# A change to a kernel

A Trainium2 kernel in raw Bass. Each change is traced through the code before it is run; then its result is given, and at the end why.

## The inputs

The reference program's inputs, by name, type and shape:

~~~text
x: float32 [4, 2048, 512]
ctx_768: float32 [4, 77, 384]
L0_xattn_W_text: float32 [512, 512]
L0_xattn_b_text: float32 [512]
L0_xattn_W_audio: float32 [384, 512]
L0_xattn_b_audio: float32 [512]
L0_xattn_W_out: float32 [512, 512]
L0_xattn_b_out: float32 [512]
L0_xattn_g1: float32 [512]
L0_xattn_beta1: float32 [512]
L0_xattn_g2: float32 [512]
L0_xattn_beta2: float32 [512]
L0_xattn_g_out: float32 [512]
L0_xattn_beta_out: float32 [512]
~~~

## The kernel

This version passes the check below. Parts that the changes do not touch are left out, as marked.

~~~python
from contextlib import ExitStack
import concourse.bass as bass
from concourse import mybir
F32 = mybir.dt.float32
F32R = mybir.dt.float32r
ALU = mybir.AluOpType
ACT = mybir.ActivationFunctionType
AX_X = mybir.AxisListType.X
P = 128
EPS = 1e-5
def cross_attention(nc, x, ctx, w_text, b_text, w_audio, b_audio, w_out, b_out,
                    g1, beta1, g2, beta2, g_out, beta_out, out):
    B, L, D = x.shape
    _, S, DA = ctx.shape
    H = w_text.shape[1]
    KD, KA, KH = D // P, DA // P, H // P
    SCALE = float(H) ** -0.5
    assert D == H == 4 * P and DA % P == 0 and S < P
    T = 2
    ROWS = T * P
    STEPS = B * L // ROWS
    PER_BATCH = L // ROWS
    BS = B * S
    KEYS = [(at, min(P, BS - at)) for at in range(0, BS, P)]
    SW = S + 3
    LIN, NXBAR = S, S + 1
    YW = D - P
    WIDTH = [YW + SW] + [D - k * P + SW for k in range(1, KD)]
    OFFSET = [0, WIDTH[0] + P] + [WIDTH[0] + P + sum(WIDTH[1:k]) for k in range(2, KD)]
    DIAG0 = WIDTH[0]
    COLS = sum(WIDTH) + P
    SCORE_AT = [OFFSET[k] + WIDTH[k] - SW for k in range(KD)]
    with ExitStack() as stack:
        def sb(name, shape, dt=F32):
            return stack.enter_context(nc.sbuf_tensor(name, shape, dt))
        def sem(name):
            return stack.enter_context(nc.semaphore(name))
        psT = stack.enter_context(nc.psum_tensor("psT", [P, T, 512], F32))
        psA = stack.enter_context(nc.psum_tensor("psA", [P, T, 512], F32))
        psB = stack.enter_context(nc.psum_tensor("psB", [P, 512], F32))
        psE = stack.enter_context(nc.psum_tensor("psE", [P, 512], F32))
        psO = stack.enter_context(nc.psum_tensor("psO", [P, T, 512], F32))
        ident = sb("ident", [P, P])
        proj_hi = sb("proj_hi", [P, B, COLS], F32R)
        proj_lo = sb("proj_lo", [P, B, COLS], F32R)
        val_hi = sb("val_hi", [S, B, H], F32R)
        val_lo = sb("val_lo", [S, B, H], F32R)
        score_c = sb("score_c", [P, B, SW])
        score_d = sb("score_d", [P, B, S])
        gain = sb("gain", [P, H])
        shift = sb("shift", [P, H])
        neg_half = sb("neg_half", [P, 4])
        eps_sum = sb("eps_sum", [P, T])
        xs = sb("xs", [P, B, T, D])
        x_hi = sb("x_hi", [P, 2, T, D], F32R)
        x_lo = sb("x_lo", [P, 2, T, D], F32R)
# ... lines 57 to 67 left out
        prob_lo = sb("prob_lo", [S, 2, T * P], F32R)
        hid = sb("hid", [P, 2, T, H])
        sq_sum = sb("sq_sum", [P, B, T])
        var2 = sb("var2", [P, B, T])
        rstd2 = sb("rstd2", [P, B, T])
        shift2 = sb("shift2", [P, B, T])
# ... lines 74 to 134 stand in the diff
        proj_psum, sc_ready, quad_ready = sem("proj_psum"), sem("sc_ready"), sem("quad_ready")
        var_sum, var_ready, rstd_ready = sem("var_sum"), sem("var_ready"), sem("rstd_ready")
        logits_ready = sem("logits_ready")
        max_ready = sem("max_ready")
        prob_ready = sem("prob_ready")
        inv_ready, probT_psum = sem("inv_ready"), sem("probT_psum")
        prob_hi_ready, prob_lo_ready = sem("prob_hi_ready"), sem("prob_lo_ready")
        mix_psum, hid_ready, sq_ready = sem("mix_psum"), sem("hid_ready"), sem("sq_ready")
        var2_ready, rstd2_ready, shift2_ready = sem("var2_ready"), sem("rstd2_ready"), sem("shift2_ready")
# ... lines 144 to 150 stand in the diff
                    body(b, i, lambda lag: True)
            for b in range(B):
                body(b, STEPS // B, lambda lag, b=b: b - lag < 0)
        def wait_if_positive(eng, s, per, i, const):
            value = per * B * i + const
            if isinstance(i, int) and value <= 0:
                return
            eng.wait_ge(s, value)
# ... lines 159 to 173 stand in the diff
                        sp.dma_start(xs[:, b, t, :], src).then_inc(x_loaded[b][t], 16)
                if live(5):
                    q, j = (b - 5) % B, i + (b - 5) // B
                    wait_if_positive(sp, out_ready, T, i, T * (b - 5) + T)
                    dst = out[q, bass.ds(j * ROWS, ROWS), :].rearrange("(p t) d -> p t d", t=T)
                    sp.dma_start(dst, zs[:, q, :, :]).then_inc(out_stored[q], 16)
# ... lines 180 to 192 left out
        def _(pool):
# ... lines 194 to 202 left out
            for buf in (proj_hi, proj_lo):
                for k in range(KD):
                    at = SCORE_AT[k]
                    nc.gpsimd.memset(f32(buf[:, :, at + S:at + SW]), 0.0).then_inc(pool_own, 1)
            pool.wait_ge(pool_own, 3 + 2 * KD)
            for k in range(KD):
# ... lines 209 to 218 stand in the diff
            nc.gpsimd.tensor_scalar(gain[:], gain[:], float(H) ** 0.5, 0.0, ALU.mult, ALU.add).then_inc(gain_ready, 1)
            pool.wait_ge(gain_ready, 1)
            def body(b, i, live):
# ... lines 222 to 238 left out
                if live(4):
                    q = (b - 4) % B
                    for t in range(T):
                        wait_if_positive(pool, zg_ready, T, i, T * (b - 4) + t + 1)
                        nc.gpsimd.tensor_tensor(zs[:, q, t, :], zs[:, q, t, :], shift[:], ALU.add).then_inc(out_ready, 1)
# ... lines 244 to 304 stand in the diff
                nc.scalar.activation(x_hi[:, b % 2, t, :], psT[:, t, :], ACT.Copy).then_inc(x_hi_ready, 1)
            def square(b, i, t):
# ... lines 307 to 309 left out
                nc.scalar.activation(waste_act[:, t, :], hid[:, (b - 3) % 2, t, :], ACT.Square,
                                     bias=sc[:, q, t, NXBAR:NXBAR + 1],
                                     accum_out=sq_sum[:, q, t:t + 1]).then_inc(sq_ready, 1)
            def body(b, i, live):
# ... lines 314 to 333 left out
                if live(3):
# ... lines 335 to 337 left out
                    if not isinstance(stored, int) or stored > 0:
                        act.wait_ge(out_stored[q], 16 * stored)
# ... lines 340 to 345 stand in the diff
            own = [0]
            def link(ins):
# ... lines 348 to 458 stand in the diff
                                        ALU.subtract).then_inc(x_lo_ready, 1)
            def quadratic(b, i, t, lag):
                q = (b - lag) % B
                wait_if_positive(dve, proj_psum, T, i, T * (b - lag) + t + 1)
                nc.vector.tensor_tensor(sc[:, q, t, :], psA[:, t, YW:YW + SW], score_c[:, q, :], ALU.add).then_inc(sc_ready, 1)
                wait_if_positive(dve, quad_ready, T, i, T * (b - lag - 1) + t + 1)
                nc.vector.tensor_tensor_reduce(out=waste_dve[:, 2 * t, 0:YW], in0=psA[:, t, 0:YW], in1=xs[:, q, t, P:D],
                                               scale=1.0, scalar=0.0, op0=ALU.mult, op1=ALU.add,
                                               accum_out=quad_a[:, q, t:t + 1])
                wait_if_positive(dve, sc_ready, T, i, T * (b - lag) + t + 1)
                nc.vector.tensor_tensor_reduce(out=waste_dve[:, 2 * t + 1, 0:P], in0=psB[:, 0:P], in1=xs[:, q, t, 0:P],
                                               scale=1.0, scalar=sc[:, q, t, LIN:LIN + 1], op0=ALU.mult, op1=ALU.add,
                                               accum_out=quad_b[:, q, t:t + 1]).then_inc(quad_ready, 1)
# ... lines 472 to 477 left out
            def body(b, i, live):
# ... lines 479 to 505 left out
                if live(2):
                    wait_if_positive(dve, prob_hi_ready, 1, i, b - 1)
                    nc.vector.tensor_tensor(prob_lo[:, b % 2, :], psE[0:S, 0:T * P], f32(prob_hi[:, b % 2, :]),
# ... lines 509 to 544 stand in the diff
            pe.wait_ge(beta1_loaded, 16)
# ... lines 546 to 608 stand in the diff
                for n in range(first, first + count):
                    part, w, k = PASSES[n]
                    skip = 0 if k == 0 else (k - 1) * P
                    nc.tensor.matmul(psA[:, t, skip:YW + SW], part[:, par, t, k * P:(k + 1) * P],
                                     w[:, q, OFFSET[k]:OFFSET[k] + WIDTH[k]], start=(n == 0), stop=(n == len(PASSES) - 1))
            def project_diagonal(b, i, t):
                q, par = (b - 1) % B, (b - 1) % 2
                wait_if_positive(pe, quad_ready, T, i, T * (b - 1) + t)
                for n in range(3):
                    part, w, _ = PASSES[n]
                    last = nc.tensor.matmul(psB[:, 0:P], part[:, par, t, 0:P], w[:, q, DIAG0:DIAG0 + P],
# ... lines 620 to 626 stand in the diff
                    project(b, i, 0, 0, len(PASSES))
                    project_diagonal(b, i, 0)
# ... lines 629 to 632 left out
                if live(2):
                    wait_if_positive(pe, prob_ready, T, i, T * (b - 2) + T)
                    wait_if_positive(pe, prob_lo_ready, 1, i, b - 2)
                    for t in range(T):
                        last = nc.tensor.transpose(psE[0:S, t * P:(t + 1) * P], prob[:, b % 2, t, :], ident[:])
                    last.then_inc(probT_psum, 1)
                if live(1):
                    project(b, i, 1, half, len(PASSES) - half)
                    project_diagonal(b, i, 1)
# ... lines 642 to 647 stand in the diff
                            last = nc.tensor.matmul(psO[:, t, :], pr[:, b % 2, t * P:(t + 1) * P], v[:, q, :],
                                                    start=(n == 0), stop=(n == 2))
# ... lines 650 to 670 left out
~~~

## The check

Each version is built for the chip and then run in the instruction-level simulator with its race detector on. The run must end, and the outputs must be finite and agree with the reference within bounds. A version can fail by a data race, a semaphore race, a deadlock, NaN or inf, wrong values, a read of memory that it has not written, or a refusal by the build. The simulator fills memory that was never written with NaN and refuses most reads of bytes that still belong to an earlier tile.

## Change 1, to the kernel above

~~~diff
--- before.py
+++ after.py
@@ -74,61 +74,76 @@
         zs = sb("zs", [P, B, T, H])
         waste_dve = sb("waste_dve", [P, 4, H], mybir.dt.bfloat16)
         waste_act = sb("waste_act", [P, 2, H], mybir.dt.bfloat16)
-        wt = sb("wt", [P, KD, H])
-        wa = sb("wa", [P, KA, H])
-        wo = sb("wo", [P, KH, H])
-        cx = sb("cx", [S, B, DA])
-        cxT = sb("cxT", [P, KA, BS])
-        wtT = sb("wtT", [P, KH, D])
-        wgT = sb("wgT", [P, KH, D])
         vec_rows = sb("vec_rows", [4 * KH, P])
         vec_cols = sb("vec_cols", [P, 4 * KH])
         g1s = sb("g1s", [P, KH])
         bt_rows = sb("bt_rows", [P, H])
         beta1_rows = sb("beta1_rows", [P, H])
         bo_rows = sb("bo_rows", [P, H])
-        btT = sb("btT", [P, KH, P])
+        btT_hi = sb("btT_hi", [P, KH, P], F32R)
+        btT_lo = sb("btT_lo", [P, KH, P], F32R)
         beta1T = sb("beta1T", [P, KH, P])
         sums = sb("sums", [P, 16])
+        osums = sb("osums", [P, KH + 1])
         lin = sb("lin", [P, KD])
+        wa = sb("wa", [P, KA, H])
+        cxT = sb("cxT", [P, KA, BS])
         vT = sb("vT", [P, KH, BS])
-        osums = sb("osums", [P, KH + 1])
+        vT_hi = sb("vT_hi", [P, KH, BS], F32R)
+        vT_lo = sb("vT_lo", [P, KH, BS], F32R)
+        kg_hi = sb("kg_hi", [P, KH, BS], F32R)
+        kg_lo = sb("kg_lo", [P, KH, BS], F32R)
+        wo_hi = sb("wo_hi", [P, KH, H], F32R)
+        wo_lo = sb("wo_lo", [P, KH, H], F32R)
+        kvar = sb("kvar", [P, 4])
+        krstd = sb("krstd", [P, 4])
         room = [zs[:].rearrange("p b t h -> p (b t h)"), hid[:].rearrange("p c t h -> p (c t h)")]
         used = [0, 0]
         def borrow(where, n):
             used[where] += n
             assert used[where] <= room[where].shape[1]
             return room[where][:, used[where] - n:used[where]]
-        vbuf = borrow(0, B * H).rearrange("p (b h) -> p b h", b=B)[0:S]
+        values = borrow(0, B * H)
+        vbuf = values.rearrange("p (b h) -> p b h", b=B)[0:S]
+        cx = values[:, 0:B * DA].rearrange("p (b d) -> p b d", b=B)[0:S]
         kSq = borrow(0, KH * BS).rearrange("p (k n) -> p k n", k=KH)
         kSqSum = borrow(0, BS)
         kT = borrow(1, KH * BS).rearrange("p (k n) -> p k n", k=KH)
         mean_of = borrow(1, P)
         ones = borrow(1, P)
         diag = borrow(1, BS)
-        kvar = sb("kvar", [P, 4])
-        krstd = sb("krstd", [P, 4])
-        wt_loaded, wa_loaded, wo_loaded = sem("wt_loaded"), sem("wa_loaded"), sem("wo_loaded")
+        wt = xs[:, 0:2].rearrange("p b t d -> p (b t) d")
+        wo = xs[:, 2:4].rearrange("p b t d -> p (b t) d")
+        wtT_hi = x_hi[:].rearrange("p c t d -> p (c t) d")
+        wtT_lo = x_lo[:].rearrange("p c t d -> p (c t) d")
+        wt_loaded = [sem(f"wt_loaded{n}") for n in range(2)]
+        wa_loaded, wo_loaded = sem("wa_loaded"), sem("wo_loaded")
         ctx_loaded, vec_loaded = sem("ctx_loaded"), sem("vec_loaded")
         bt_loaded, beta1_loaded, bo_loaded = sem("bt_loaded"), sem("beta1_loaded"), sem("bo_loaded")
-        gs_loaded = sem("gs_loaded")
-        ident_ready, ones_ready = sem("ident_ready"), sem("ones_ready")
+        gs_loaded, t_copied = sem("gs_loaded"), sem("t_copied")
+        ident_ready, ones_ready, gain_ready = sem("ident_ready"), sem("ones_ready"), sem("gain_ready")
         cxT_psum, cxT_ready = sem("cxT_psum"), sem("cxT_ready")
         vec_psum, vec_ready = sem("vec_psum"), sem("vec_ready")
         g1s_ready = sem("g1s_ready")
-        vT_psum, vT_ready = sem("vT_psum"), sem("vT_ready")
-        wc_ready, wtT_psum, wtT_ready, wgT_ready = sem("wc_ready"), sem("wtT_psum"), sem("wtT_ready"), sem("wgT_ready")
-        bc_ready, rowsT_psum, rowsT_ready = sem("bc_ready"), sem("rowsT_psum"), sem("rowsT_ready")
+        vT_psum, vT_ready, vT_hi_ready, vT_lo_ready = sem("vT_psum"), sem("vT_ready"), sem("vT_hi_ready"), sem("vT_lo_ready")
+        wsum_act, wc_ready, wtT_psum = sem("wsum_act"), sem("wc_ready"), sem("wtT_psum")
+        wtT_hi_ready, wtT_lo_ready, lin_ready = sem("wtT_hi_ready"), sem("wtT_lo_ready"), sem("lin_ready")
+        bc_ready, rowsT_psum, rowsT_ready, btT_hi_ready = sem("bc_ready"), sem("rowsT_psum"), sem("rowsT_ready"), sem("btT_hi_ready")
         g_psum, g_hi, g_lo = sem("g_psum"), sem("g_hi"), sem("g_lo")
         mean_psum, kc_ready, ksq_ready, kvar_psum = sem("mean_psum"), sem("kc_ready"), sem("ksq_ready"), sem("kvar_psum")
+        ksqsum_ready, diag_ready, krows_psum = sem("ksqsum_ready"), sem("diag_ready"), sem("krows_psum")
         kvar_ready, krstd_ready, kn_ready, kT_ready = sem("kvar_ready"), sem("krstd_ready"), sem("kn_ready"), sem("kT_ready")
-        gain_ready, ksqsum_ready = sem("gain_ready"), sem("ksqsum_ready")
-        diag_ready, krows_psum = sem("diag_ready"), sem("krows_psum")
-        osums_ready, wo_ready, bo_ready = sem("osums_ready"), sem("wo_ready"), sem("bo_ready")
+        kg_hi_ready, kg_lo_ready = sem("kg_hi_ready"), sem("kg_lo_ready")
+        osums_ready, wo_hi_ready, wo_ready, bo_ready = sem("osums_ready"), sem("wo_hi_ready"), sem("wo_ready"), sem("bo_ready")
         val_psum, val_ready, val_hi_ready, val_lo_ready = sem("val_psum"), sem("val_ready"), sem("val_hi_ready"), sem("val_lo_ready")
         m_psum, m_hi, m_lo, cd_psum, cd_ready = sem("m_psum"), sem("m_hi"), sem("m_lo"), sem("cd_psum"), sem("cd_ready")
-        proj_ready0, extras_ready = sem("proj_ready0"), sem("extras_ready")
+        extras_ready, lin_hi_ready, lin_lo_ready = sem("extras_ready"), sem("lin_hi_ready"), sem("lin_lo_ready")
         dve_own, pool_own, act_own = sem("dve_own"), sem("pool_own"), sem("act_own")
+        W_BANK = (psT[:, 0], psT[:, 1], psO[:, 0], psO[:, 1])
+        V_BANK = (psA[:, 0], psA[:, 1], psB[:], psE[:])
+        VAL_BANK = (psB[:], psE[:], psB[:], psA[:, 1])
+        M_BANK = (psO[:, 0], psO[:, 1], psE[:], psB[:])
+        T_PARTS = [(0, DIAG0, P), (0, 0, YW)] + [(k, OFFSET[k], D - k * P) for k in range(1, KD)]
         x_loaded = [[sem(f"x_loaded{b}{t}") for t in range(T)] for b in range(B)]
         out_stored = [sem(f"out_stored{b}") for b in range(B)]
         xT_psum, x_hi_ready, x_lo_ready = sem("xT_psum"), sem("x_hi_ready"), sem("x_lo_ready")
@@ -144,7 +159,7 @@
         z_ready, zg_ready, out_ready = sem("z_ready"), sem("zg_ready"), sem("out_ready")
         f32 = lambda ap: ap.bitcast(F32)
         def pipeline(eng, body):
-            for b in range(B):
+            for b in range(1, B):
                 body(b, 0, lambda lag, b=b: b - lag >= 0)
             with eng.Fori(1, STEPS // B) as i:
                 for b in range(B):
@@ -159,15 +174,25 @@
         block = stack.enter_context(nc.Block())
         @block.sync
         def _(sp):
-            sp.dma_start(wt[:], w_text.rearrange("(k p) h -> p k h", p=P)).then_inc(wt_loaded, 16)
+            sp.dma_start(cx, ctx.rearrange("b s d -> s b d")).then_inc(ctx_loaded, 16)
+            wt_rows = w_text.rearrange("(k p) h -> p k h", p=P)
+            for n in range(2):
+                sp.dma_start(wt[:, 2 * n:2 * n + 2, :], wt_rows[:, 2 * n:2 * n + 2, :]).then_inc(wt_loaded[n], 16)
             sp.dma_start(wa[:], w_audio.rearrange("(k p) h -> p k h", p=P)).then_inc(wa_loaded, 16)
-            sp.dma_start(wo[:], w_out.rearrange("(k p) h -> p k h", p=P)).then_inc(wo_loaded, 16)
-            for n, row in enumerate((bo_rows,)):
-                sp.dma_start(row[:], b_out.rearrange("(a h) -> a h", a=1).to_broadcast([P, H])).then_inc(bo_loaded, 16)
-            sp.dma_start(gain[:], g_out.rearrange("(a h) -> a h", a=1).to_broadcast([P, H])).then_inc(gs_loaded, 16)
-            sp.dma_start(shift[:], beta_out.rearrange("(a h) -> a h", a=1).to_broadcast([P, H])).then_inc(gs_loaded, 16)
+            sp.dma_start(wo, w_out.rearrange("(k p) h -> p k h", p=P)).then_inc(wo_loaded, 16)
             def body(b, i, live):
                 if live(0):
+                    if isinstance(i, int) and i == 0:
+                        if b == 0:
+                            sp.wait_ge(wtT_psum, KH)
+                            sp.wait_ge(lin_ready, KD)
+                        if b == 2:
+                            for part, (k, at, n) in enumerate(T_PARTS):
+                                for buf, made in ((proj_hi, g_hi), (proj_lo, g_lo)):
+                                    sp.wait_ge(made, part + 1)
+                                    one = f32(buf[:, 0:1, at:at + n])
+                                    sp.dma_start(f32(buf[:, 1:B, at:at + n]), one.to_broadcast([P, B - 1, n])).then_inc(t_copied, 16)
+                            sp.wait_ge(wo_ready, KH)
                     for t in range(T):
                         wait_if_positive(sp, hid_ready, T, i, T * (b - B) + t + 1)
                         src = x[b, bass.ds(i * ROWS, ROWS), :].rearrange("(p t) d -> p t d", t=T)[:, t, :]
@@ -209,10 +234,10 @@
                 at = SCORE_AT[k] + NXBAR
                 nc.gpsimd.memset(f32(proj_hi[:, :, at:at + 1]), -1.0 / D).then_inc(extras_ready, 1)
             pool.wait_ge(osums_ready, 1)
-            nc.gpsimd.tensor_scalar(bo_rows[:], bo_rows[:], osums[:, KH:KH + 1], 0.0, ALU.add, ALU.add).then_inc(bo_ready, 1)
-            pool.wait_ge(pool_own, 3 + 2 * KD)
-            for k in range(KH):
-                nc.gpsimd.tensor_scalar(wo[:, k, :], wo[:, k, :], osums[:, k:k + 1], 0.0, ALU.add, ALU.add).then_inc(wo_ready, 1)
+            nc.gpsimd.tensor_scalar(bo_rows[:], bo_rows[:], 1.0, osums[:, KH:KH + 1], ALU.mult, ALU.add).then_inc(bo_ready, 1)
+            for k in range(KH):
+                pool.wait_ge(vT_hi_ready, k + 1)
+                nc.gpsimd.tensor_tensor(vT_lo[:, k, :], vT[:, k, :], f32(vT_hi[:, k, :]), ALU.subtract).then_inc(vT_lo_ready, 1)
             pool.wait_ge(kvar_ready, 1)
             nc.gpsimd.tensor_tensor(krstd[:, 0:3], kvar[:, 0:3], neg_half[:, 0:3], ALU.pow).then_inc(krstd_ready, 1)
             pool.wait_ge(gs_loaded, 32)
@@ -244,61 +269,80 @@
             pipeline(pool, body)
         @block.scalar
         def _(act):
-            act.dma_start(cx[:], ctx.rearrange("b s d -> s b d")).then_inc(ctx_loaded, 16)
             for n, v in enumerate((g1, g2, beta2, b_audio)):
                 act.dma_start(vec_rows[n * KH:(n + 1) * KH, :], v.rearrange("(k p) -> k p", p=P)).then_inc(vec_loaded, 16)
-            act.dma_start(bt_rows[:], b_text.rearrange("(a h) -> a h", a=1).to_broadcast([P, H])).then_inc(bt_loaded, 16)
-            act.dma_start(beta1_rows[:], beta1.rearrange("(a h) -> a h", a=1).to_broadcast([P, H])).then_inc(beta1_loaded, 16)
+            def load_row(row, v, loaded):
+                act.dma_start(row[:], v.rearrange("(a h) -> a h", a=1).to_broadcast([P, H])).then_inc(loaded, 16)
+            load_row(bt_rows, b_text, bt_loaded)
+            act.wait_ge(ones_ready, 1)
+            nc.scalar.activation(waste_act[:, 0, 0:1], mean_of[:, 0:1], ACT.Exp).then_inc(act_own, 1)
             for k in range(KA):
                 act.wait_ge(cxT_psum, k + 1)
-                nc.scalar.activation(cxT[:, k, :], (psA[:, 0], psA[:, 1], psB)[k][:, 0:BS], ACT.Copy).then_inc(cxT_ready, 1)
+                nc.scalar.activation(cxT[:, k, :], V_BANK[k][:, 0:BS], ACT.Copy).then_inc(cxT_ready, 1)
+            load_row(beta1_rows, beta1, beta1_loaded)
+            load_row(bo_rows, b_out, bo_loaded)
+            load_row(gain, g_out, gs_loaded)
+            load_row(shift, beta_out, gs_loaded)
+            for n, k in enumerate((1, 3)):
+                act.wait_ge(wt_loaded[n], 16)
+                act.wait_ge(act_own, n + 1)
+                nc.scalar.activation(waste_act[:, 0, :], wt[:, k, :], ACT.Copy, scale=-1.0 / H,
+                                     accum_out=sums[:, k:k + 1]).then_inc(act_own, 1)
+                wsum_done = n + 2
+            for k in range(KH):
+                act.wait_ge(wtT_psum, k + 1)
+                nc.scalar.activation(wtT_hi[:, k, :], W_BANK[k], ACT.Copy).then_inc(wtT_hi_ready, 1)
             act.wait_ge(vec_ready, 1)
             for k in range(KH):
                 act.wait_ge(vT_psum, k + 1)
-                nc.scalar.activation(vT[:, k, :], (psT[:, 0], psT[:, 1], psO[:, 0], psO[:, 1])[k][:, 0:BS], ACT.Identity,
+                nc.scalar.activation(vT[:, k, :], V_BANK[k][:, 0:BS], ACT.Identity,
                                      bias=vec_cols[:, 3 * KH + k:3 * KH + k + 1]).then_inc(vT_ready, 1)
             act.wait_ge(wo_loaded, 16)
             act.wait_ge(bo_loaded, 16)
             for k in range(KH + 1):
                 row = wo[:, k, :] if k < KH else bo_rows[:]
-                if k >= 2:
-                    act.wait_ge(act_own, k - 1)
+                act.wait_ge(act_own, wsum_done + max(k - 1, 0))
                 last = nc.scalar.activation(waste_act[:, k % 2, :], row, ACT.Copy, scale=-1.0 / H, accum_out=osums[:, k:k + 1])
                 last.then_inc(act_own if k < KH else osums_ready, 1)
-            act.wait_ge(g1s_ready, 1)
-            for k in range(KH):
-                act.wait_ge(wtT_ready, k + 1)
-                nc.scalar.activation(wgT[:, k, :], wtT[:, k, :], ACT.Copy, scale=g1s[:, k:k + 1]).then_inc(wgT_ready, 1)
+            def t_hi(parts):
+                for k, at, n in parts:
+                    act.wait_ge(g_psum, k + 1)
+                    if k == 0:
+                        skip = 0 if at == DIAG0 else P
+                        nc.scalar.activation(proj_hi[:, 0, at:at + n], W_BANK[k][:, skip:skip + n], ACT.Copy,
+                                             scale=(1.0 if at == DIAG0 else 2.0) / H).then_inc(g_hi, 1)
+                    else:
+                        last = nc.scalar.activation(proj_hi[:, 0, at:at + P], W_BANK[k][:, 0:P], ACT.Copy, scale=1.0 / H)
+                        if n > P:
+                            last = nc.scalar.activation(proj_hi[:, 0, at + P:at + n], W_BANK[k][:, P:n], ACT.Copy, scale=2.0 / H)
+                        last.then_inc(g_hi, 1)
+            t_hi(T_PARTS[0:2])
+            for k in range(KH):
+                act.wait_ge(kc_ready, k + 1)
+                nc.scalar.activation(kSq[:, k, :], kT[:, k, :], ACT.Square).then_inc(ksq_ready, 1)
+            t_hi(T_PARTS[2:])
             act.wait_ge(rowsT_psum, 1)
-            for k in range(KH):
-                nc.scalar.activation(btT[:, k, :], psB[:, k * P:(k + 1) * P], ACT.Copy, scale=g1s[:, k:k + 1])
+            nc.scalar.activation(btT_hi[:], psB[:], ACT.Copy).then_inc(btT_hi_ready, 1)
             act.wait_ge(rowsT_psum, 2)
             nc.scalar.activation(beta1T[:], psE[:], ACT.Copy, scale=SCALE).then_inc(rowsT_ready, 1)
-            for k in range(KH):
-                act.wait_ge(kc_ready, k + 1)
-                nc.scalar.activation(kSq[:, k, :], kT[:, k, :], ACT.Square).then_inc(ksq_ready, 1)
-            for k in range(KD):
-                act.wait_ge(g_psum, k + 1)
-                src = (psA[:, 0], psA[:, 1], psO[:, 0], psO[:, 1])[k]
-                at = DIAG0 if k == 0 else OFFSET[k]
-                last = nc.scalar.activation(proj_hi[:, 0, at:at + P], src[:, 0:P], ACT.Copy, scale=1.0 / H)
-                if k < KD - 1:
-                    n = D - (k + 1) * P
-                    at = 0 if k == 0 else OFFSET[k] + P
-                    last = nc.scalar.activation(proj_hi[:, 0, at:at + n], src[:, P:P + n], ACT.Copy, scale=2.0 / H)
-                last.then_inc(g_hi, 1)
-            for b in range(B):
+            def value_hi(b):
                 act.wait_ge(val_ready, b + 1)
                 nc.scalar.activation(val_hi[:, b, :], vbuf[:, b, :], ACT.Copy).then_inc(val_hi_ready, 1)
             for k in range(KH):
                 act.wait_ge(kn_ready, k + 1)
                 nc.scalar.activation(kT[:, k, :], kT[:, k, :], ACT.Identity,
                                      bias=vec_cols[:, 2 * KH + k:2 * KH + k + 1]).then_inc(kT_ready, 1)
+                if k >= 1:
+                    act.wait_ge(kT_ready, k)
+                    nc.scalar.activation(kg_hi[:, k - 1, :], kT[:, k - 1, :], ACT.Copy, scale=g1s[:, k - 1:k]).then_inc(kg_hi_ready, 1)
+            act.wait_ge(kT_ready, KH)
+            nc.scalar.activation(kg_hi[:, KH - 1, :], kT[:, KH - 1, :], ACT.Copy, scale=g1s[:, KH - 1:KH]).then_inc(kg_hi_ready, 1)
+            for b in range(3):
+                value_hi(b)
             for k in range(KD):
                 act.wait_ge(m_psum, k + 1)
-                src = (psA[:, 0], psA[:, 1], psO[:, 0], psO[:, 1])[k]
                 nc.scalar.activation(proj_hi[:, :, SCORE_AT[k]:SCORE_AT[k] + S],
-                                     src[:, 0:BS].rearrange("p (b s) -> p b s", b=B), ACT.Copy).then_inc(m_hi, 1)
+                                     M_BANK[k][:, 0:BS].rearrange("p (b s) -> p b s", b=B), ACT.Copy).then_inc(m_hi, 1)
             def hi_part(b, i, t):
                 wait_if_positive(act, xT_psum, T, i, T * b + t + 1)
                 wait_if_positive(act, proj_psum, T, i, T * (b - 2) + t + 1)
@@ -340,6 +384,9 @@
                     for t in range(T):
                         nc.scalar.activation(zs[:, q, t, :], hid[:, (b - 3) % 2, t, :], ACT.Identity,
                                              bias=shift2[:, q, t:t + 1], scale=rstd2[:, q, t:t + 1]).then_inc(z_ready, 1)
+            for t in range(T):
+                hi_part(0, 0, t)
+            value_hi(3)
             pipeline(act, body)
         @block.vector
         def _(dve):
@@ -348,111 +395,124 @@
                 own[0] += 1
                 ins.then_inc(dve_own, 1)
                 dve.wait_ge(dve_own, own[0])
-            dve.wait_ge(wt_loaded, 16)
-            link(nc.vector.reduce_sum(sums[:, 0:KD], wt[:], axis=AX_X))
-            link(nc.vector.tensor_scalar(sums[:, 0:KD], sums[:, 0:KD], -1.0 / H, None, ALU.mult))
-            for k in range(KD):
+            for n in range(2):
+                k = 2 * n
+                dve.wait_ge(wt_loaded[n], 16)
+                link(nc.vector.reduce_sum(sums[:, 8 + k:9 + k], wt[:, k, :], axis=AX_X))
+                link(nc.vector.tensor_scalar(sums[:, k:k + 1], sums[:, 8 + k:9 + k], -1.0 / H, None, ALU.mult))
                 nc.vector.tensor_scalar(wt[:, k, :], wt[:, k, :], sums[:, k:k + 1], None, ALU.add).then_inc(wc_ready, 1)
+                dve.wait_ge(act_own, n + 2)
+                nc.vector.tensor_scalar(wt[:, k + 1, :], wt[:, k + 1, :], sums[:, k + 1:k + 2], None, ALU.add).then_inc(wc_ready, 1)
             dve.wait_ge(vec_psum, 1)
             nc.vector.tensor_copy(vec_cols[:], psE[:, 0:4 * KH]).then_inc(vec_ready, 1)
             dve.wait_ge(vec_ready, 1)
             nc.vector.tensor_scalar(g1s[:], vec_cols[:, 0:KH], SCALE, None, ALU.mult).then_inc(g1s_ready, 1)
+            for k in range(KH):
+                dve.wait_ge(wtT_hi_ready, k + 1)
+                nc.vector.tensor_tensor(wtT_lo[:, k, :], W_BANK[k], f32(wtT_hi[:, k, :]), ALU.subtract).then_inc(wtT_lo_ready, 1)
             dve.wait_ge(bt_loaded, 16)
             link(nc.vector.reduce_sum(sums[:, 4:5], bt_rows[:], axis=AX_X))
-            link(nc.vector.tensor_scalar(sums[:, 4:5], sums[:, 4:5], -1.0 / H, None, ALU.mult))
-            nc.vector.tensor_scalar(bt_rows[:], bt_rows[:], sums[:, 4:5], None, ALU.add).then_inc(bc_ready, 1)
-            for k in range(KH):
-                dve.wait_ge(wtT_psum, k + 1)
-                src = (psA[:, 0], psA[:, 1], psO[:, 0], psO[:, 1])[k]
-                if k >= 2:
-                    dve.wait_ge(vT_ready, k + 1)
-                nc.vector.tensor_copy(wtT[:, k, :], src).then_inc(wtT_ready, 1)
+            link(nc.vector.tensor_scalar(sums[:, 5:6], sums[:, 4:5], -1.0 / H, None, ALU.mult))
+            nc.vector.tensor_scalar(bt_rows[:], bt_rows[:], sums[:, 5:6], None, ALU.add).then_inc(bc_ready, 1)
             dve.wait_ge(bc_ready, 1)
             dve.wait_ge(wc_ready, KD)
-            nc.vector.tensor_tensor_reduce(out=waste_dve[:, 3, :], in0=bt_rows[:], in1=bt_rows[:], scale=1.0 / H, scalar=EPS,
-                                           op0=ALU.mult, op1=ALU.add, accum_out=sums[:, 5:6]).then_inc(dve_own, 1)
             for k in range(KD):
-                if k == KD - 1:
-                    dve.wait_ge(dve_own, own[0] + 1)
-                nc.vector.tensor_tensor_reduce(out=waste_dve[:, (k + 3) % 3 if k < 3 else 3, :], in0=wt[:, k, :], in1=bt_rows[:],
-                                               scale=2.0 / H, scalar=0.0,
-                                               op0=ALU.mult, op1=ALU.add, accum_out=lin[:, k:k + 1]).then_inc(dve_own, 1)
-            own[0] += 1 + KD
-            dve.wait_ge(dve_own, own[0])
+                nc.vector.tensor_tensor_reduce(out=waste_dve[:, k, :], in0=wt[:, k, :], in1=bt_rows[:], scale=2.0 / H, scalar=0.0,
+                                               op0=ALU.mult, op1=ALU.add, accum_out=lin[:, k:k + 1]).then_inc(lin_ready, 1)
+            for k in range(KH):
+                dve.wait_ge(vT_ready, k + 1)
+                nc.vector.tensor_copy(vT_hi[:, k, :], vT[:, k, :]).then_inc(vT_hi_ready, 1)
+            dve.wait_ge(lin_ready, KD)
+            nc.vector.tensor_tensor_reduce(out=waste_dve[:, 0, :], in0=bt_rows[:], in1=bt_rows[:], scale=1.0 / H, scalar=EPS,
+                                           op0=ALU.mult, op1=ALU.add, accum_out=sums[:, 6:7]).then_inc(dve_own, 1)
+            own[0] += 1
             dve.wait_ge(extras_ready, 1 + KD)
-            for b in range(B):
-                nc.vector.tensor_copy(score_c[:, b, LIN:LIN + 1], sums[:, 5:6])
             for k in range(KD):
                 at = SCORE_AT[k] + LIN
-                for b in range(B):
-                    last = nc.vector.tensor_copy(proj_hi[:, b, at:at + 1], lin[:, k:k + 1])
-            link(last)
+                nc.vector.tensor_copy(proj_hi[:, :, at], lin[:, k:k + 1].to_broadcast([P, B])).then_inc(lin_hi_ready, 1)
+            dve.wait_ge(dve_own, own[0])
+            nc.vector.tensor_copy(score_c[:, :, LIN], sums[:, 6:7].to_broadcast([P, B]))
+            dve.wait_ge(lin_hi_ready, KD)
             for k in range(KD):
                 at = SCORE_AT[k] + LIN
-                for b in range(B):
-                    last = nc.vector.tensor_tensor(proj_lo[:, b, at:at + 1], lin[:, k:k + 1],
-                                                   f32(proj_hi[:, b, at:at + 1]), ALU.subtract)
+                nc.vector.tensor_tensor(proj_lo[:, :, at], lin[:, k:k + 1].to_broadcast([P, B]),
+                                        f32(proj_hi[:, :, at]), ALU.subtract).then_inc(lin_lo_ready, 1)
+            def t_lo(parts):
+                for part, (k, at, n) in parts:
+                    dve.wait_ge(g_hi, part + 1)
+                    if k == 0:
+                        skip = 0 if at == DIAG0 else P
+                        nc.vector.scalar_tensor_tensor(proj_lo[:, 0, at:at + n], W_BANK[k][:, skip:skip + n],
+                                                       (1.0 if at == DIAG0 else 2.0) / H, f32(proj_hi[:, 0, at:at + n]),
+                                                       ALU.mult, ALU.subtract).then_inc(g_lo, 1)
+                    else:
+                        last = nc.vector.scalar_tensor_tensor(proj_lo[:, 0, at:at + P], W_BANK[k][:, 0:P], 1.0 / H,
+                                                              f32(proj_hi[:, 0, at:at + P]), ALU.mult, ALU.subtract)
+                        if n > P:
+                            last = nc.vector.scalar_tensor_tensor(proj_lo[:, 0, at + P:at + n], W_BANK[k][:, P:n], 2.0 / H,
+                                                                  f32(proj_hi[:, 0, at + P:at + n]), ALU.mult, ALU.subtract)
+                        last.then_inc(g_lo, 1)
+            t_lo(list(enumerate(T_PARTS))[0:2])
             dve.wait_ge(mean_psum, 1)
             for k in range(KH):
-                nc.vector.tensor_tensor(kT[:, k, :], vT[:, k, :], psT[:, 0, 0:BS], ALU.subtract).then_inc(kc_ready, 1)
+                nc.vector.tensor_tensor(kT[:, k, :], vT[:, k, :], psA[:, 0, 0:BS], ALU.subtract).then_inc(kc_ready, 1)
             for k in range(1, KH):
                 dve.wait_ge(ksq_ready, k + 1)
                 if k > 1:
                     dve.wait_ge(ksqsum_ready, k - 1)
                 nc.vector.tensor_tensor(kSqSum, kSq[:, 0, :] if k == 1 else kSqSum, kSq[:, k, :], ALU.add).then_inc(ksqsum_ready, 1)
-            for k in range(KD):
-                dve.wait_ge(g_hi, k + 1)
-                src = (psA[:, 0], psA[:, 1], psO[:, 0], psO[:, 1])[k]
-                at = DIAG0 if k == 0 else OFFSET[k]
-                last = nc.vector.scalar_tensor_tensor(proj_lo[:, 0, at:at + P], src[:, 0:P], 1.0 / H,
-                                                      f32(proj_hi[:, 0, at:at + P]), ALU.mult, ALU.subtract)
-                if k < KD - 1:
-                    n = D - (k + 1) * P
-                    at = 0 if k == 0 else OFFSET[k] + P
-                    last = nc.vector.scalar_tensor_tensor(proj_lo[:, 0, at:at + n], src[:, P:P + n], 2.0 / H,
-                                                          f32(proj_hi[:, 0, at:at + n]), ALU.mult, ALU.subtract)
-                last.then_inc(g_lo, 1)
-            dve.wait_ge(kvar_psum, 1)
             link(nc.vector.memset(kvar[:], 1.0))
-            for n, (at, w) in enumerate(KEYS):
-                last = nc.vector.tensor_scalar(kvar[0:w, n:n + 1], psT[0:w, 1, n:n + 1], EPS, None, ALU.add)
-            last.then_inc(kvar_ready, 1)
+            dve.wait_ge(osums_ready, 1)
+            for k in range(KH):
+                nc.vector.tensor_scalar(wo_hi[:, k, :], wo[:, k, :], osums[:, k:k + 1], None, ALU.add).then_inc(wo_hi_ready, 1)
+                if k == 1:
+                    dve.wait_ge(kvar_psum, 1)
+                    for n, (at, w) in enumerate(KEYS):
+                        last = nc.vector.tensor_scalar(kvar[0:w, n:n + 1], psA[0:w, 1, n:n + 1], EPS, None, ALU.add)
+                    last.then_inc(kvar_ready, 1)
+                if k >= 1:
+                    dve.wait_ge(wo_hi_ready, k)
+                    nc.vector.scalar_tensor_tensor(wo_lo[:, k - 1, :], wo[:, k - 1, :], osums[:, k - 1:k], f32(wo_hi[:, k - 1, :]),
+                                                   ALU.add, ALU.subtract).then_inc(wo_ready, 1)
+            dve.wait_ge(wo_hi_ready, KH)
+            nc.vector.scalar_tensor_tensor(wo_lo[:, KH - 1, :], wo[:, KH - 1, :], osums[:, KH - 1:KH], f32(wo_hi[:, KH - 1, :]),
+                                           ALU.add, ALU.subtract).then_inc(wo_ready, 1)
             dve.wait_ge(krstd_ready, 1)
             for n, (at, w) in enumerate(KEYS):
                 last = nc.vector.tensor_scalar(diag[0:w, at:at + w], ident[0:w, 0:w], krstd[0:w, n:n + 1], None, ALU.mult)
             last.then_inc(diag_ready, 1)
-            for b in range(B):
+            t_lo(list(enumerate(T_PARTS))[2:])
+            dve.wait_ge(btT_hi_ready, 1)
+            nc.vector.tensor_tensor(btT_lo[:], psB[:].rearrange("p (k m) -> p k m", k=KH), f32(btT_hi[:]), ALU.subtract).then_inc(rowsT_ready, 1)
+            dve.wait_ge(krows_psum, 1)
+            for k in range(KH):
+                nc.vector.scalar_tensor_tensor(kT[:, k, :], kT[:, k, :], vec_cols[:, KH + k:KH + k + 1], psA[:, 0, 0:BS],
+                                               ALU.mult, ALU.mult).then_inc(kn_ready, 1)
+            def value(b):
                 dve.wait_ge(val_psum, b + 1)
-                if b == 0:
-                    dve.wait_ge(bo_ready, 1)
-                src = (psB, psE)[b % 2]
-                nc.vector.tensor_tensor(vbuf[:, b, :], src[0:S, :], bo_rows[0:S, :], ALU.add).then_inc(val_ready, 1)
-                if b == 0:
-                    dve.wait_ge(krows_psum, 1)
-                    for k in range(KH):
-                        nc.vector.scalar_tensor_tensor(kT[:, k, :], kT[:, k, :], vec_cols[:, KH + k:KH + k + 1], psT[:, 0, 0:BS],
-                                                       ALU.mult, ALU.mult).then_inc(kn_ready, 1)
-            dve.wait_ge(g_hi, KD)
-            dve.wait_ge(g_lo, KD)
-            for buf in (proj_hi, proj_lo):
-                for at, n in [(0, YW), (DIAG0, P)] + [(OFFSET[k], D - k * P) for k in range(1, KD)]:
-                    for b in range(1, B):
-                        last = nc.vector.tensor_copy(buf[:, b, at:at + n], f32(buf[:, 0, at:at + n]))
-            for b in range(B):
+                nc.vector.tensor_tensor(vbuf[:, b, :], VAL_BANK[b][0:S, :], bo_rows[0:S, :], ALU.add).then_inc(val_ready, 1)
+            def value_lo(b):
                 dve.wait_ge(val_hi_ready, b + 1)
                 nc.vector.tensor_tensor(val_lo[:, b, :], vbuf[:, b, :], f32(val_hi[:, b, :]), ALU.subtract).then_inc(val_lo_ready, 1)
+            dve.wait_ge(bo_ready, 1)
+            value(0)
+            for k in range(KH):
+                dve.wait_ge(kg_hi_ready, k + 1)
+                nc.vector.scalar_tensor_tensor(kg_lo[:, k, :], kT[:, k, :], g1s[:, k:k + 1], f32(kg_hi[:, k, :]),
+                                               ALU.mult, ALU.subtract).then_inc(kg_lo_ready, 1)
+            value(1)
+            value(2)
             dve.wait_ge(cd_psum, 1)
-            nc.vector.tensor_copy(score_c[:, :, 0:S], psT[:, 0, 0:BS].rearrange("p (b s) -> p b s", b=B))
+            nc.vector.tensor_copy(score_d[:], psA[:, 1, 0:BS].rearrange("p (b s) -> p b s", b=B)).then_inc(cd_ready, 1)
             dve.wait_ge(cd_psum, 2)
-            nc.vector.tensor_copy(score_d[:], psT[:, 1, 0:BS].rearrange("p (b s) -> p b s", b=B)).then_inc(cd_ready, 1)
+            nc.vector.tensor_copy(score_c[:, :, 0:S], psA[:, 0, 0:BS].rearrange("p (b s) -> p b s", b=B)).then_inc(cd_ready, 1)
+            for b in range(3):
+                value_lo(b)
             for k in range(KD):
                 dve.wait_ge(m_hi, k + 1)
-                src = (psA[:, 0], psA[:, 1], psO[:, 0], psO[:, 1])[k]
                 dst = slice(SCORE_AT[k], SCORE_AT[k] + S)
-                nc.vector.tensor_tensor(proj_lo[:, :, dst], src[:, 0:BS].rearrange("p (b s) -> p b s", b=B),
+                nc.vector.tensor_tensor(proj_lo[:, :, dst], M_BANK[k][:, 0:BS].rearrange("p (b s) -> p b s", b=B),
                                         f32(proj_hi[:, :, dst]), ALU.subtract).then_inc(m_lo, 1)
-            dve.wait_ge(m_lo, KD)
-            dve.wait_ge(cd_ready, 1)
             def lo_part(b, i, t):
                 wait_if_positive(dve, x_hi_ready, T, i, T * b + t + 1)
                 nc.vector.tensor_tensor(x_lo[:, b % 2, t, :], psT[:, t, :], f32(x_hi[:, b % 2, t, :]),
@@ -509,36 +569,59 @@
                                             ALU.subtract).then_inc(prob_lo_ready, 1)
                 if live(0):
                     lo_part(b, i, 1)
+            lo_part(0, 0, 0)
+            value(3)
+            lo_part(0, 0, 1)
+            value_lo(3)
+            dve.wait_ge(cd_ready, 2)
             pipeline(dve, body)
         @block.tensor
         def _(pe):
+            def parts3(a_hi, a_lo, b_hi, b_lo):
+                return (a_hi, b_hi), (a_hi, b_lo), (a_lo, b_hi)
             pe.wait_ge(ident_ready, 1)
             pe.wait_ge(ctx_loaded, 16)
             for k in range(KA):
                 for b in range(B):
-                    last = nc.tensor.transpose((psA[:, 0], psA[:, 1], psB)[k][:, b * S:(b + 1) * S],
-                                               cx[:, b, k * P:(k + 1) * P], ident[0:S, 0:S])
+                    last = nc.tensor.transpose(V_BANK[k][:, b * S:(b + 1) * S], cx[:, b, k * P:(k + 1) * P], ident[0:S, 0:S])
                 last.then_inc(cxT_psum, 1)
+            for j in range(KD):
+                pe.wait_ge(wc_ready, j + 1)
+                for k in range(KH):
+                    last = nc.tensor.transpose(W_BANK[k][:, j * P:(j + 1) * P], wt[:, j, k * P:(k + 1) * P], ident[:])
+                    if j == KD - 1:
+                        last.then_inc(wtT_psum, 1)
             pe.wait_ge(vec_loaded, 64)
             nc.tensor.transpose(psE[:, 0:4 * KH], vec_rows[:], ident[0:4 * KH, 0:4 * KH]).then_inc(vec_psum, 1)
             pe.wait_ge(wa_loaded, 16)
             pe.wait_ge(cxT_ready, KA)
             for k in range(KH):
-                dst = (psT[:, 0], psT[:, 1], psO[:, 0], psO[:, 1])[k]
+                if k == KH - 1:
+                    pe.wait_ge(vec_ready, 1)
                 for j in range(KA):
-                    last = nc.tensor.matmul(dst[:, 0:BS], wa[:, j, k * P:(k + 1) * P], cxT[:, j, :],
+                    last = nc.tensor.matmul(V_BANK[k][:, 0:BS], wa[:, j, k * P:(k + 1) * P], cxT[:, j, :],
                                             start=(j == 0), stop=(j == KA - 1))
                 last.then_inc(vT_psum, 1)
-            pe.wait_ge(wc_ready, KD)
-            for k in range(KH):
-                if k >= 2:
-                    pe.wait_ge(vT_ready, k + 1)
-                dst = (psA[:, 0], psA[:, 1], psO[:, 0], psO[:, 1])[k]
-                for j in range(KD):
-                    last = nc.tensor.transpose(dst[:, j * P:(j + 1) * P], wt[:, j, k * P:(k + 1) * P], ident[:])
-                last.then_inc(wtT_psum, 1)
+            def gram(k):
+                passes = [(h, a, w) for h in range(KH) for a, w in parts3(wtT_hi, wtT_lo, wtT_hi, wtT_lo)]
+                for n, (h, a, w) in enumerate(passes):
+                    last = nc.tensor.matmul(W_BANK[k][:, 0:D - k * P], a[:, h, k * P:(k + 1) * P], w[:, h, k * P:D],
+                                            start=(n == 0), stop=(n == len(passes) - 1))
+                last.then_inc(g_psum, 1)
+            pe.wait_ge(wtT_lo_ready, KH)
+            gram(0)
+            pe.wait_ge(ones_ready, 2)
+            pe.wait_ge(vT_ready, KH)
+            for k in range(KH):
+                last = nc.tensor.matmul(psA[:, 0, 0:BS], mean_of, vT[:, k, :], start=(k == 0), stop=(k == KH - 1))
+            last.then_inc(mean_psum, 1)
+            for k in range(1, KD):
+                gram(k)
+            pe.wait_ge(ksqsum_ready, KH - 1)
+            for n, (at, w) in enumerate(KEYS):
+                last = nc.tensor.matmul(psA[0:w, 1, n:n + 1], kSqSum[:, at:at + w], mean_of[:, 0:1], start=True, stop=True)
+            last.then_inc(kvar_psum, 1)
             pe.wait_ge(bc_ready, 1)
-            pe.wait_ge(vec_ready, 1)
             for k in range(KH):
                 last = nc.tensor.transpose(psB[:, k * P:(k + 1) * P], bt_rows[:, k * P:(k + 1) * P], ident[:])
             last.then_inc(rowsT_psum, 1)
@@ -546,63 +629,58 @@
             for k in range(KH):
                 last = nc.tensor.transpose(psE[:, k * P:(k + 1) * P], beta1_rows[:, k * P:(k + 1) * P], ident[:])
             last.then_inc(rowsT_psum, 1)
-            pe.wait_ge(ones_ready, 2)
-            pe.wait_ge(vT_ready, KH)
-            for k in range(KH):
-                last = nc.tensor.matmul(psT[:, 0, 0:BS], mean_of, vT[:, k, :], start=(k == 0), stop=(k == KH - 1))
-            last.then_inc(mean_psum, 1)
-            pe.wait_ge(wtT_ready, KH)
+            def values_product(b):
+                if b == 2:
+                    pe.wait_ge(val_ready, 1)
+                passes = [(h, a, w) for h in range(KH) for a, w in parts3(vT_hi, vT_lo, wo_hi, wo_lo)]
+                for n, (h, a, w) in enumerate(passes):
+                    last = nc.tensor.matmul(VAL_BANK[b][0:S, :], a[:, h, b * S:(b + 1) * S], w[:, h, :],
+                                            start=(n == 0), stop=(n == len(passes) - 1))
+                last.then_inc(val_psum, 1)
+            pe.wait_ge(diag_ready, 1)
+            for at, w in KEYS:
+                last = nc.tensor.matmul(psA[:, 0, at:at + w], ones[0:w, :], diag[0:w, at:at + w], start=True, stop=True)
+            last.then_inc(krows_psum, 1)
+            pe.wait_ge(wo_ready, KH)
+            pe.wait_ge(vT_lo_ready, KH)
+            pe.wait_ge(rowsT_ready, 2)
+            for b in range(3):
+                values_product(b)
+            pe.wait_ge(kT_ready, KH)
+            for h in range(KH):
+                last = nc.tensor.matmul(psA[:, 1, 0:BS], beta1T[:, h, :], kT[:, h, :], start=(h == 0), stop=(h == KH - 1))
+            last.then_inc(cd_psum, 1)
+            pe.wait_ge(kg_lo_ready, KH)
+            passes = [(h, a, w) for h in range(KH) for a, w in parts3(btT_hi, btT_lo, kg_hi, kg_lo)]
+            for n, (h, a, w) in enumerate(passes):
+                last = nc.tensor.matmul(psA[:, 0, 0:BS], a[:, h, :], w[:, h, :], start=(n == 0), stop=(n == len(passes) - 1))
+            last.then_inc(cd_psum, 1)
+            passes = [(h, a, w) for h in range(KH) for a, w in parts3(wtT_hi, wtT_lo, kg_hi, kg_lo)]
             for k in range(KD):
-                dst = (psA[:, 0], psA[:, 1], psO[:, 0], psO[:, 1])[k]
-                for h in range(KH):
-                    last = nc.tensor.matmul(dst[:, 0:D - k * P], wtT[:, h, k * P:(k + 1) * P], wtT[:, h, k * P:D],
-                                            start=(h == 0), stop=(h == KH - 1))
-                last.then_inc(g_psum, 1)
-                if k == 1:
-                    pe.wait_ge(ksqsum_ready, KH - 1)
-                    for n, (at, w) in enumerate(KEYS):
-                        last = nc.tensor.matmul(psT[0:w, 1, n:n + 1], kSqSum[:, at:at + w], mean_of[:, 0:1], start=True, stop=True)
-                    last.then_inc(kvar_psum, 1)
-            pe.wait_ge(wo_ready, KH)
-            pe.wait_ge(rowsT_ready, 1)
-            for b in range(B):
-                if b >= 2:
-                    pe.wait_ge(val_ready, b - 1)
-                dst = (psB, psE)[b % 2]
-                for h in range(KH):
-                    last = nc.tensor.matmul(dst[0:S, :], vT[:, h, b * S:(b + 1) * S], wo[:, h, :],
-                                            start=(h == 0), stop=(h == KH - 1))
-                last.then_inc(val_psum, 1)
-                if b == 0:
-                    pe.wait_ge(diag_ready, 1)
-                    for at, w in KEYS:
-                        last = nc.tensor.matmul(psT[:, 0, at:at + w], ones[0:w, :], diag[0:w, at:at + w], start=True, stop=True)
-                    last.then_inc(krows_psum, 1)
-            pe.wait_ge(kT_ready, KH)
-            for n, rows in enumerate((btT, beta1T)):
-                for h in range(KH):
-                    last = nc.tensor.matmul(psT[:, n, 0:BS], rows[:, h, :], kT[:, h, :], start=(h == 0), stop=(h == KH - 1))
-                last.then_inc(cd_psum, 1)
-            pe.wait_ge(wgT_ready, KH)
-            for k in range(KD):
-                pe.wait_ge(g_lo, k + 1)
-                dst = (psA[:, 0], psA[:, 1], psO[:, 0], psO[:, 1])[k]
-                for h in range(KH):
-                    last = nc.tensor.matmul(dst[:, 0:BS], wgT[:, h, k * P:(k + 1) * P], kT[:, h, :],
-                                            start=(h == 0), stop=(h == KH - 1))
+                pe.wait_ge(g_lo, len(T_PARTS))
+                pe.wait_ge(val_ready, 3)
+                for n, (h, a, w) in enumerate(passes):
+                    last = nc.tensor.matmul(M_BANK[k][:, 0:BS], a[:, h, k * P:(k + 1) * P], w[:, h, :],
+                                            start=(n == 0), stop=(n == len(passes) - 1))
                 last.then_inc(m_psum, 1)
-            pe.wait_ge(cd_ready, 1)
-            pe.wait_ge(m_lo, KD)
-            pe.wait_ge(val_lo_ready, B)
             def transpose_x(b, i, t):
                 pe.wait_ge(x_loaded[b][t], 16 * (i + 1))
                 wait_if_positive(pe, x_lo_ready, T, i, T * (b - 1) + t + 1)
                 for k in range(KD):
                     last = nc.tensor.transpose(psT[:, t, k * P:(k + 1) * P], xs[:, b, t, k * P:(k + 1) * P], ident[:])
                 last.then_inc(xT_psum, 1)
+            pe.wait_ge(g_lo, len(T_PARTS))
+            for t in range(T):
+                transpose_x(0, 0, t)
+            pe.wait_ge(cd_ready, 2)
+            values_product(3)
+            pe.wait_ge(m_lo, KD)
+            pe.wait_ge(lin_lo_ready, KD)
             PASSES = [(a, w, k) for k in range(KD) for a, w in ((x_hi, proj_hi), (x_hi, proj_lo), (x_lo, proj_hi))]
             def project(b, i, t, first, count):
                 q, par = (b - 1) % B, (b - 1) % 2
+                if isinstance(i, int) and (i, b, t, first) == (0, 2, 0, 0):
+                    pe.wait_ge(t_copied, 2 * 16 * len(T_PARTS))
                 if first == 0:
                     wait_if_positive(pe, x_lo_ready, T, i, T * (b - 1) + t + 1)
                     wait_if_positive(pe, quad_ready, T, i, T * (b - 2) + t + 1)
@@ -620,7 +698,7 @@
                                             start=(n == 0), stop=(n == 2))
                 last.then_inc(proj_psum, 1)
             def body(b, i, live):
-                half = len(PASSES) // 2
+                half = len(PASSES) // 3
                 if live(0):
                     transpose_x(b, i, 0)
                 if live(1):
@@ -642,6 +720,8 @@
                 if live(2):
                     q = (b - 2) % B
                     wait_if_positive(pe, prob_lo_ready, 1, i, b - 1)
+                    if isinstance(i, int) and (i, b) == (0, 2):
+                        pe.wait_ge(val_lo_ready, B)
                     for t in range(T):
                         wait_if_positive(pe, hid_ready, T, i, T * (b - 3) + t + 1)
                         for n, (pr, v) in enumerate(((prob_hi, val_hi), (prob_hi, val_lo), (prob_lo, val_hi))):
~~~

### Trace

1. The diff, hunk by hunk.
   - Storage: wt, wo, cx, wtT, wgT and btT lose their own tensors. wt/wo alias `xs`, wtT_hi/lo alias `x_hi`/`x_lo`, cx aliases vbuf's bytes in `zs`. New hi/lo pairs: btT, vT, kg, wo. New bank tables and T_PARTS.
   - `pipeline` prologue starts at b=1.
   - SP: new load order, waits at b=0 and b=2, broadcast DMAs on t_copied.
   - Pool: vT_lo replaces the wo update.
   - ACT: dummy Exp, two wt sums, wtT_hi, split t_hi, kg_hi, reordered values; hi_part(0,0) hoisted.
   - DVE: the matching lo parts, lin columns, wo_hi/lo, reordering, lo_part(0,0) hoisted.
   - PE: three-pass products, new banks, transpose_x(0,0) hoisted, t_copied and val_lo_ready waits moved in, `half` becomes 4.

2. Shapes. The diff slices xs 0:2 and 2:4, VAL_BANK has four entries, so B=4. `kvar[:, 0:3]` and the old three-bank tuple fit KA=3 and at most three KEYS, so BS is at most 384. Removed bytes per partition: 8192·4 + 6144 + 2048 = 40960. Added: btT pair 4096, wo pair 16384, four BS tensors of 16·BS. At BS=384 the growth is about 4 KiB, at BS=308 it is negative; the total cannot be formed.

3. Does the shorter prologue lose body(0,0)? PE hoists transpose_x(0,0,t), ACT hi_part(0,0,t), DVE lo_part(0,0,t). Printed Pool work has lag 4. SP needs body(0,0) for x[0]. If SP used `pipeline`, its lag-5 branch at i=1, b=0 would give j = 1 + (-5)//4 = -1, an out-of-range row in the passing version. SP therefore must drive its body by its own lines, which are left out; the new `if b == 0` agrees.

4. xs over wt. x[0] loads wait for wtT_psum 4 and lin_ready 4. Readers of wt: ACT sums (DVE waits act_own 2, then 3, before rewriting rows 1 and 3), DVE's own sums and in-place rewrites, PE transposes, DVE lin. The wtT_psum increments sit on the last j, and matmuls complete in order. All readers are covered.

5. xs over wo. x[2] waits wo_ready 4. ACT's sums precede osums_ready, which DVE waits; wo_hi then wo_lo are waited through wo_hi_ready. The last wo_lo gives the fourth wo_ready, so the overwrite follows every read.

6. x_hi over wtT_hi. hi_part(0,0,t) waits xT_psum t+1. PE issues transpose_x after all m products, the last readers of wtT. The Trainium skill's tensor-engine page states matmuls start and complete in program order. x_lo follows x_hi_ready.

7. cx under vbuf. cx's transposes reach cxT_psum, then cxT_ready, which PE waits before vT; val_psum comes later. vbuf reaches zs[:,0:2]; the first z write there follows mix, and mix at b=2 waits val_lo_ready 4.

8. act_own. Exp gives 1, the sums 2 and 3, wsum_done=3. Osums k=0 and 1 wait 3, k=2 waits 4, k=3 waits 5, k=4 waits 6. Each slot's previous writer is then finished. Does ones_ready 1 cover mean_of? The memsets are left out.

9. rowsT_ready now has two producers: ACT's beta1T and DVE's btT_lo. PE waits only for 2, which needs both; no smaller wait is printed. t_copied gets 10 DMAs·16=160, and the wait is 2·16·5=160, the full total.

10. Deadlock walk. DVE wc lets PE transpose, then vec_psum; DVE copies vec before wtT_lo; ACT makes wtT_hi before vT, and needs only wtT_psum. PE runs vT, gram(0), mean, grams 1–3. ACT gives g_hi 2, DVE t_lo then kc, ACT ksq, DVE ksqsum 3, PE kvar, DVE kvar_ready, Pool krstd after vT_lo. DVE diag precedes krows and kn. ACT's kT/kg needs kn; PE products 0–2 need value(0) for b=2. DVE kg_lo, value(1), value(2), cd. PE m waits val_ready 3. At the tail: hi_part(0,0), lo_part 0, PE product 3 after cd_ready 2, value(3), lo_part 1, value_hi(3), value_lo(3). No cycle appears.

11. PSUM reuse. psE: vec, then vT k=3 after vec_ready, beta1 after vT_ready 4, value 1 after rowsT_ready 2, m[2] after val_ready 3. psB the same, with value 2 after val_ready 1. psA1: vT, kvar, d, product 3 after cd_ready 2. project at t=1 overwrites psA1 after x_lo_ready 2, incremented by lo_part(0,0,1), behind value(3) on DVE's strict FIFO; quadratic's first reduce, with no increment of its own, already relies on that order before quad_ready.

12. Reads within one bank: `t_hi` for k==0 increments g_hi after DIAG0 (psT bank 0, columns 0:128), then reads columns 128:512 of that bank. DVE's t_lo waits g_hi 1 and may read columns 0:128 meanwhile. The old code incremented only after both reads. Nothing orders this ACT read against the DVE read. The Trainium skill's PSUM page says two engines reading one bank and quadrant at once collide on silicon. Both are reads of bytes neither writes; the check here is the simulator's detector, and whether it counts a read pair is not shown. This remains a real exposure.

13. The removed g1s_ready wait: ACT reads g1s in kg_hi after kn_ready, incremented by DVE far later than g1s. DVE has since waited on its own later increments too (dve_own, lin_ready), so the write is complete for both.

14. proj copies. The DMAs write only T columns of rows 1..3; score and lin columns are disjoint. project at (0,2,0,0) has q=1 and waits t_copied; b=1 uses q=0, covered by g_lo 5, m_lo 4 and lin_lo 4.

15. Operands. wtT_lo, btT_lo and t_lo take one PSUM input each; Pool's vT_lo is all SBUF. `btT_hi[:]` from `psB[:]` has the shape pair beta1T/psE already had. F32R stationary slices of S columns at b·S in values_product are new; the Trainium skill does not say whether an odd S is refused. kg now carries g1s on the key side, the same product; three-pass hi/lo keeps precision.

16. Weighing: no missing writer, cycle or ambiguous wait was found. The riskiest new overwrite is x_hi over wtT_hi, closed by `wait_if_positive(act, xT_psum, ...)`. The open risk is the ACT/DVE read pair in psT bank 0, a possible B, then a build refusal over F32R slices. The forecast is that the version passes, with moderate confidence.

Verdict before the run: it passes the check (chance of passing: 63 in 100).

### Result

The version failed with a data race.

~~~text
PsumBankConflict: PSUM bank conflict (core 0): DVE READ(psT) and the earlier Activation READ(psT) both use PSUM bank 0, partitions 0-31, and nothing orders them: the earlier instruction is Activation instruction #30 and engine DVE is only synchronized with Activation instructions through #29.
Prior Instruction I-491 : ACT Activation wait:S[g_psum]>=1 out=[dt.float32r@proj_hi_set:[[6400, 128], [1, 384]]] in=[dt.float32@psT_set+128:[[1024, 128], [1, 384]], 0, 0.00390625, 0] func=ActivationFunctionType.Copy  update:S[g_hi]++1
Current Instruction I-839 : DVE TensorScalarPtr wait:S[g_hi]>=1 out=[dt.float32r@proj_lo_set+464:[[6400, 128], [1, 128]]] in=[dt.float32@psT_set:[[1024, 128], [1, 128]], 0.001953125, dt.float32@proj_hi_set+464:[[6400, 128], [1, 128]]] op0=AluOpType.mult reverse0=False op1=AluOpType.subtract reverse1=False apply_transpose=False is_tensor_scalar_addr=False is_scalar_tensor_tensor=True is_tensor_tensor_scan=False negate_second_output=False  update:S[g_lo]++1
~~~

## Trying a fix

Step 12 found this: I-491 is the ACT read of psT columns 128 to 511, and I-839 the DVE read of columns 0 to 127, released by g_hi at 1. DVE must see g_hi reach 2 before touching bank 0; later parts have one bank each.

~~~diff
--- before.py
+++ after.py
@@ -440,5 +440,5 @@
             def t_lo(parts):
                 for part, (k, at, n) in parts:
-                    dve.wait_ge(g_hi, part + 1)
+                    dve.wait_ge(g_hi, max(part + 1, 2))
                     if k == 0:
                         skip = 0 if at == DIAG0 else P
~~~

ACT makes g_hi 2 with its second and last read of psT bank 0, so both DVE reads of that bank now follow it. Parts 2 to 4 keep their counts. No cycle arises: `t_hi(T_PARTS[0:2])` needs only g_psum 1. No count or storage changes. The printed ACT and DVE pairs at wtT, btT, M_BANK and x_hi/x_lo hand the bank over after the ACT read. The remaining risk is a later fault that this stop hid, in the left-out lines or the moved tail. Chance of passing: 82 in 100.

The patched version passed the check.

The run confirms that making DVE's part 0 wait for `g_hi` 2 clears the race and that the check finds no other fault; the patched version was not run on a chip. It cures the fault and gives up only the unsafe overlap on bank 0. "its second and last read of psT bank 0" holds for the Gram product alone: `hi_part(0, 0, 0)` reads that bank later. An ACT wait on `g_lo` 1 between its two reads was another place.

## Why change 1 failed

Two engines must not access one PSUM bank and 32-partition quadrant at once, two reads and disjoint columns included. The rule is in the check's message and on the Trainium skill's PSUM page. Before the change, ACT's two reads of the product's bank, then psA bank 0, shared one increment, so DVE's wait covered both.

A chip could be harmed too: the PSUM page reports that ScalarE and VectorE reads overlapping in one bank and quadrant raise `PSUM_COLLISION` and mostly return wrong data. Whether these two instructions overlap there is not run.

The trace in hindsight. Step 12 found the exact pair and cited the rule, then left open whether it fails the check: "Both are reads of bytes neither writes; the check here is the simulator's detector, and whether it counts a read pair is not shown." The check counts any data race as a failure, and the cited PSUM page counts reads against reads, at disjoint columns, as a collision. The removed lines pointed the same way: one `last.then_inc(g_hi, 1)` followed both reads, a form that the new code keeps for k of 1 and above.

Step 16 then named "the ACT/DVE read pair in psT bank 0" as the open risk and still forecast a pass. With no line ordering the pair, the forecast should have been a failure by data race.

Step 15's worry about F32R slices did not stop this build: the run reached the simulator, and the patched version passed.

To carry over. When a change splits one semaphore increment into several over parts of the same PSUM bank, check that each access of a second engine to that bank and 32-partition quadrant is ordered, before or after, against every access of the first, because reads against reads collide too.
